# A change to a kernel

A Trainium2 kernel in raw Bass. Each change is traced through the code before it is run; then its result is given, and at the end why.

## The inputs

The reference program's inputs, by name, type and shape:

~~~text
x: float32 [16, 128, 128]
ctx_1024: float32 [16, 77, 128]
g_xattn: float32 [1]
g_ffn: float32 [1]
L0_xattn_Wq: float32 [128, 128]
L0_xattn_Wk: float32 [128, 128]
L0_xattn_Wv: float32 [128, 128]
L0_xattn_gru_wih: float32 [384, 128]
L0_xattn_gru_whh: float32 [384, 128]
L0_xattn_gru_bih: float32 [384]
L0_xattn_gru_bhh: float32 [384]
L0_xattn_slot_norm_w: float32 [128]
L0_xattn_input_norm_w: float32 [128]
L0_ffn_Wg: float32 [128, 8]
L0_ffn_W_in: float32 [8, 128, 512]
L0_ffn_W_out: float32 [8, 256, 128]
~~~

## The kernel

This version passes the check below. Parts that the changes do not touch are left out, as marked.

~~~python
from contextlib import ExitStack
import concourse.bass as bass
from concourse import mybir
F32 = mybir.dt.float32
BF16 = mybir.dt.bfloat16
I32 = mybir.dt.int32
ALU = mybir.AluOpType
ACT = mybir.ActivationFunctionType
AX = mybir.AxisListType
P = 128
D = 128
K = 128
NUM_ITERS = 3
LN_EPS = 1e-5
# ... lines 15 to 17 left out
GB = 4
GN = GB * K
TOPK = 2
def flamingo_block(nc, x, ctx_in, g_xattn, g_ffn, Wq, Wk, Wv, wih, whh, bih, bhh, slot_w, input_w, Wg, W_in, W_out,
                   out):
    B, _, _ = x.shape
    M = ctx_in.shape[1]
    E = Wg.shape[1]
    F = W_out.shape[1]
    G = B // GB
    NS = G * NUM_ITERS
    CAP = -(-TOPK * B * K * 5 // (4 * E))
    CH = CAP // P
    WIN = 2 * CAP
# ... lines 32 to 38 left out
    NCT = [6, 5, 5]
# ... lines 40 to 42 left out
    with ExitStack() as st:
        def sb(name, shape, dt=F32):
            return st.enter_context(nc.sbuf_tensor(name, shape, dt))
# ... lines 46 to 48 left out
        windows = nc.dram_tensor("windows", [E * WIN, ROW], F32, kind="Internal").ap()
        x_tok = sb("x_tok", [P, B, D])
        ctx_tok = sb("ctx_tok", [M, B, D])
        wq_sb = sb("wq_sb", [P, D])
        wk_sb = sb("wk_sb", [P, D])
        wv_sb = sb("wv_sb", [P, D])
        wih_sb = sb("wih_sb", [P, 3, D])
        whh_sb = sb("whh_sb", [P, 3, D])
        wg_sb = sb("wg_sb", [P, E])
        prow = sb("prow", [8, D])
        gts = sb("gts", [P, 2])
        tg = sb("tg", [P, 2])
        win_w = sb("win_w", [P, 2, 2 * F])
        wout_w = sb("wout_w", [P, 2, FC, D])
        ident = sb("ident", [P, P])
# ... lines 64 to 70 left out
        cols = sb("cols", [P, 8])
        hcols = sb("hcols", [P, 6])
        rzb = sb("rzb", [P, 2])
        wvT = sb("wvT", [P, D])
        mT = sb("mT", [P, D])
# ... lines 76 to 82 stand in the diff
        cms = sb("cms", [M, B])
        rstd_c = sb("rstd_c", [M, B])
        st6 = sb("st6", [P, B, 6])
        mv0 = sb("mv0", [P, B, 2])
        vi0 = sb("vi0", [P, B])
# ... lines 88 to 93 stand in the diff
        ssum = sb("ssum", [P, GB])
        sjunk = sb("sjunk", [P, GB, D])
        sms = sb("sms", [P, GB])
        scores = sb("scores", [P, GB, M])
# ... lines 98 to 111 left out
        cand = sb("cand", [P, GN])
        diff = sb("diff", [P, GN])
        gdiff = sb("gdiff", [P, GN])
# ... lines 115 to 123 stand in the diff
        osum = sb("osum", [P, TOPK * E])
        before = sb("before", [P, G + 1, TOPK * E], BF16)
        earg = sb("earg", [P, GB, E])
# ... lines 127 to 129 left out
        nw_i = sb("nw_i", [P, GB], I32)
        nw_y = sb("nw_y", [P, GB])
        nw_t = sb("nw_t", [P, GB])
        prod = sb("prod", [P, GB, TOPK, E])
# ... lines 134 to 156 left out
        bank = [st.enter_context(nc.psum_tensor(f"bank{i}", [P, 512], F32)) for i in range(8)]
        score_ps, turn_ps = bank[0], bank[1]
# ... lines 159 to 161 left out
        names = ("ld_rows ld_wqk ld_wv ld_whh ld_wih ld_wg ld_g consts ident_ok pre_mm pre_act pre_dve cols_ok "
                 "csq_ok csum_ok cms_ok rstdc_ok st0_ok mv0_ok ve0_ok rs0_ok sq0_ok sqe_ok rstd_ready slots0_ok "
                 "hcols_ok biases_ok tg_ok vones_ok "
# ... lines 165 to 171 stand in the diff
        S = {n: sem(n) for n in names}
        ld_share = [sem(f"ld_share{g}") for g in range(G)]
# ... lines 174 to 202 stand in the diff
            sp.wait_ge(S["consts"], 4)
            for e in range(E):
                dst = windows[e * WIN + CAP:(e + 1) * WIN, :].rearrange("(p c) r -> p (c r)", c=CH)
                sp.dma_start(dst, zeros[:]).then_inc(S["zeroed"], 16)
            for g in range(TOPK * G):
                sp.dma_start(shares[g * GN:(g + 1) * GN, :].rearrange("(p c) d -> p (c d)", c=GB),
                             zeros[:, 0:GN]).then_inc(S["prefilled"], 16)
            sp.wait_ge(S["start_ok"], 1)
            sp.wait_ge(S["scattered"], 16 * B * TOPK)
            for e in range(E):
                first = sp.value_load(start[0:1, e:e + 1], min_val=e * WIN, max_val=e * WIN + CAP)
                if e >= 2:
                    sp.wait_ge(S["winT_done"], e - 1)
                    sp.wait_ge(S["gate_ok"], e - 1)
# ... lines 217 to 219 left out
                if e >= 2:
                    sp.wait_ge(S["unit_done"], 2 * FC * (e - 1))
                    sp.dma_start(win_w[:, e % 2, :], W_in[e]).then_inc(S[f"ld_win{e % 2}"], 16)
                    sp.wait_ge(S["outB_done"], e - 1)
                    sp.dma_start(wout_w[:, e % 2], W_out[e].rearrange("(c p) h -> p c h", p=P))\
                        .then_inc(S[f"ld_wout{e % 2}"], 16)
            for k in range(2):
                sp.wait_ge(S[f"shared{k}"], 16 * CH * E // 2)
# ... lines 228 to 233 left out
            for g in range(G):
                sp.wait_ge(S["out_ready"], g + 1)
                sp.dma_start(out[g * GB:(g + 1) * GB].rearrange("b p d -> p b d"),
                             x1[:, g * GB:(g + 1) * GB, :]).then_inc(S["stored"], 16)
            sp.wait_ge(S["stored"], 16 * G)
        @block.gpsimd
        def _(pool):
            pool.memset(neg_half[:], -0.5).then_inc(S["consts"], 1)
            pool.memset(ident[:], 0.0).then_inc(S["ident_ok"], 1)
# ... lines 243 to 248 stand in the diff
                               pattern=[[1, P]], channel_multiplier=-1).then_inc(S["consts"], 1)
            pool.memset(zeros[:], 0.0).then_inc(S["consts"], 1)
# ... lines 251 to 255 left out
                      allow_small_or_imprecise_dtypes=True).then_inc(S["consts"], 1)
            pool.iota(rows_sb[:, :, TOK1], [[P, B]], base=1, channel_multiplier=1,
# ... lines 258 to 279 stand in the diff
                pool.wait_ge(S["rstd_ready"], G + s - 2)
                pool.tensor_scalar(sms[:], ssum[:], 1.0 / D, RMS_EPS, ALU.mult, ALU.add)\
                    .then_inc(S["sms_ready"], 1)
                pool.wait_ge(S["sms_ready"], s - 1)
                pool.wait_ge(S["scores_out"], s)
# ... lines 285 to 290 stand in the diff
                    pool.wait_ge(S["zeroed"], 16 * E)
                for b in range(g * GB, (g + 1) * GB):
                    for k in range(TOPK):
# ... lines 294 to 298 left out
            for e in range(E):
                pool.wait_ge(S["idx_ok"], e + 1)
                if e == 0:
                    pool.wait_ge(S["prefilled"], 16 * TOPK * G)
# ... lines 303 to 309 left out
        def _(act):
            def load_x(g):
                act.dma_start(x_tok[:, g * GB:(g + 1) * GB, :],
                              x[g * GB:(g + 1) * GB].rearrange("b p d -> p b d")).then_inc(ld_x[g], 16)
# ... lines 314 to 326 stand in the diff
                for b in range(g * GB, (g + 1) * GB):
                    act.wait_ge(ld_ctx[0 if b < CT0[1] else 1 if b < CT0[2] else 2], 16)
                    last = nc.scalar.activation(csq[:, b, :], ctx_tok[:, b, :], ACT.Square,
                                                accum_out=csum[:, b:b + 1])
                last.then_inc(S["csum_ok"], 1)
            def take(i):
                what, part, bk, who = jobs[i]
                act.wait_ge(S["pre_mm"], i + 1)
                if what == "ctxT":
                    b0, n = CT0[part], NCT[part]
                    src, dst = bank[bk][:, 0:n * M], ctxT[:, b0:b0 + n, :].rearrange("p b m -> p (b m)")
                elif what == "slots0T":
                    src = bank[bk][:]
                    dst = slotsT[:, part * GB:(part + 1) * GB, :].rearrange("p b k -> p (b k)")
                else:
                    src = bank[bk][:, 0:3 * D]
# ... lines 343 to 358 stand in the diff
                if not isinstance(s, int) or s >= 2:
                    act.wait_ge(S["upd_done"], s - 1)
# ... lines 361 to 374 left out
            def candidate(s):
                act.wait_ge(S["narg_ready"], s + 1)
                if not isinstance(s, int) or s >= 1:
                    act.wait_ge(S["state_ready"], s)
                nc.scalar.activation(cand[:], narg[:], ACT.Tanh, bias=cols[:, 2:3]).then_inc(S["cand_ready"], 1)
            def step(s, g, with_stats=True, with_next=True):
# ... lines 381 to 385 left out
                nc.scalar.activation(updT[:], bank[2][:], ACT.Copy).then_inc(S["updT_out"], 1)
# ... lines 387 to 389 left out
                if not isinstance(s, int) or s >= 1:
                    act.wait_ge(S["rhn_ok"], s)
                nc.scalar.activation(hnb[:], hn_ps[:], ACT.Identity, bias=hcols[:, 5:6], scale=0.5)\
# ... lines 393 to 413 stand in the diff
                last.then_inc(S["rows_ready"], 1)
            def route_exp(g):
# ... lines 416 to 423 stand in the diff
            nc.scalar.activation(tg[:], gts[:], ACT.Tanh).then_inc(S["tg_ok"], 1)
            for s in range(NS - 2):
                step(s, s % G, with_stats=s >= 2)
            step(NS - 2, 2, with_stats=False)
            rows(0)
# ... lines 429 to 437 stand in the diff
                if e >= 2:
                    act.wait_ge(S["unit_done"], 2 * FC * (e - 1))
                nc.scalar.activation(winT[:, e % 2, 0:4 * P], bank[4][:], ACT.Copy)
# ... lines 441 to 457 left out
        def _(pe):
            def prepare(i):
                what, part, bk, who = jobs[i]
                for k in range(i):
                    if jobs[k][2] == bk:
                        pe.wait_ge(*taken(k))
                if what == "params":
                    pe.wait_ge(S["ld_rows"], 64)
                    nc.tensor.transpose(bank[bk][:, 0:8], prow[:], ident[0:8, 0:8])
                    pe.wait_ge(S["ld_wqk"], 32)
                    nc.tensor.matmul(bank[bk][:, 256:384], wk_sb[:], wq_sb[:], start=True, stop=True)
                    pe.wait_ge(S["ld_wv"], 16)
                    last = nc.tensor.transpose(bank[bk][:, 128:256], wv_sb[:], ident[:])
                elif what == "ctxT":
                    pe.wait_ge(S["ident_ok"], 2)
                    pe.wait_ge(ld_ctx[part], 16)
                    for n in range(NCT[part]):
                        last = nc.tensor.transpose(bank[bk][:, n * M:(n + 1) * M], ctx_tok[:, CT0[part] + n, :],
                                                   ident[0:M, 0:M])
                elif what == "slots0T":
                    pe.wait_ge(S["slots0_ok"], part + 1)
# ... lines 479 to 484 stand in the diff
                    b0, n = CT0[part], NCT[part]
                    last = nc.tensor.matmul(bank[bk][:, 0:n * M], mT[:],
                                            ctxT[:, b0:b0 + n, :].rearrange("p b m -> p (b m)"),
                                            start=True, stop=True)
                elif what == "v":
                    pe.wait_ge(*taken(job("params", 0)))
                    last_b = part * GB + GB - 1
                    pe.wait_ge(*taken(job("ctxT", 0 if last_b < CT0[1] else 1 if last_b < CT0[2] else 2)))
                    for j in range(GB):
                        last = nc.tensor.matmul(bank[bk][0:M, j * D:(j + 1) * D], ctxT[:, part * GB + j, :], wvT[:],
                                                start=True, stop=True)
                else:
                    pe.wait_ge(S["ld_" + what[:3]], 16)
                    w = {"whhT": whh_sb, "wihT": wih_sb}[what]
                    for c in range(3):
                        last = nc.tensor.transpose(bank[bk][:, c * D:(c + 1) * D], w[:, c, :], ident[:])
                last.then_inc(S["pre_mm"], 1)
            def score(s, g):
                if not isinstance(s, int) or s >= 1:
                    pe.wait_ge(S["scores_out"], s)
                if not isinstance(s, int) or s >= G:
# ... lines 506 to 512 stand in the diff
                pe.wait_ge(S["scores_out"], s + 1)
                if stats_before is not None:
# ... lines 515 to 518 left out
            def turn_state(s, g):
                pe.wait_ge(S["state_ready"], s + 1)
                for j in range(GB):
                    last = nc.tensor.transpose(turn_ps[:, j * D:(j + 1) * D], slotsT[:, g * GB + j, :], ident[:])
                last.then_inc(S["state_turned"], 1)
# ... lines 524 to 550 left out
            def gates_x(s):
                pe.wait_ge(S["updT_out"], s + 1)
                nc.tensor.matmul(hr_ps[:], wihT[:, 0, :], updT[:], start=False, stop=True).then_inc(S["r_gate"], 1)
                nc.tensor.matmul(hz_ps[:], wihT[:, 1, :], updT[:], start=False, stop=True).then_inc(S["z_gate"], 1)
# ... lines 555 to 580 stand in the diff
                for j in range(1, GB):
                    for k in range(j, GB):
                        nc.tensor.matmul(o[:, k * W:(k + 1) * W], ones_b[:], now[:, (j - 1) * W:j * W],
                                         start=False, stop=False, skip_group_check=True)
# ... lines 585 to 594 stand in the diff
            def step(s, g, stats_before):
# ... lines 596 to 604 left out
            for s in range(NS - 2):
# ... lines 606 to 628 stand in the diff
            def turn_window(e):
# ... lines 630 to 672 left out
        def _(dve):
            def bc(ap, n):
                return ap.unsqueeze(ap.ndim).to_broadcast(list(ap.shape) + [n])
            nc.vector.memset(before[:, 0, :], 0.0).then_inc(S["before_ok"], 1)
            nc.vector.memset(rows_sb[:, :, D + 1:ROW], 0.0).then_inc(S["vones_ok"], 1)
            nc.vector.memset(v_one[:, :, D:D + 1], 1.0).then_inc(S["vones_ok"], 1)
            def norm_x(g):
                dve.wait_ge(ld_x[g], 16)
                for b in range(g * GB, (g + 1) * GB):
                    last = nc.vector.bn_stats(st6[:, b, :], x_tok[:, b, :])
                last.then_inc(S["st0_ok"], 1)
                dve.wait_ge(S["st0_ok"], g + 1)
                for b in range(g * GB, (g + 1) * GB):
                    last = nc.vector.bn_aggr(mv0[:, b, :], st6[:, b, :])
                last.then_inc(S["mv0_ok"], 1)
                c = slice(g * GB, (g + 1) * GB)
                dve.wait_ge(S["mv0_ok"], g + 1)
                nc.vector.tensor_scalar(ve0[:, c], mv0[:, c, 1], LN_EPS, None, ALU.add).then_inc(S["ve0_ok"], 1)
                dve.wait_ge(S["ve0_ok"], g + 1)
                nc.vector.reciprocal(vi0[:, c], ve0[:, c]).then_inc(S["sq0_ok"], 1)
                dve.wait_ge(S["sq0_ok"], 2 * g + 1)
# ... lines 694 to 703 stand in the diff
                        .then_inc(S["cols_ok"], 1)
                    nc.vector.tensor_scalar(mT[:], bank[bk][:, 256:384], cols[:, 7:8], SCALE, ALU.mult, ALU.mult)\
# ... lines 706 to 735 stand in the diff
                nc.vector.tensor_reduce(nmax_raw[:], turn_ps[0:M, :].rearrange("p (b k) -> p b k", k=K), AX.X,
# ... lines 737 to 742 left out
            def norm_probs(s, g):
                dve.wait_ge(S["exp_done"], s + 1)
                nc.vector.reciprocal(zinv[:], zsum[:]).then_inc(S["zinv_ok"], 1)
                dve.wait_ge(S["zinv_ok"], s + 1)
                nc.vector.tensor_tensor(probs[:, g % 2], probs[:, g % 2], bc(zinv[:], K), ALU.mult)\
                    .then_inc(S["probs_ready"], 1)
            def norm_update(s):
                dve.wait_ge(S["upd_done"], s + 1)
                for h in range(2):
                    src = bank[2 + h][:].rearrange("p (b w) -> p b w", w=256)[:, :, D]
# ... lines 753 to 759 left out
                for h in range(2):
                    src = bank[2 + h][:].rearrange("p (b w) -> p b w", w=256)[:, :, 0:D]
# ... lines 762 to 769 left out
            def cand_arg(s):
# ... lines 771 to 774 left out
                nc.vector.tensor_tensor(narg[:], rhn[:], xn_ps[:], ALU.add).then_inc(S["narg_ready"], 1)
            def new_state(s, g):
                state = slotsT[:, g * GB:(g + 1) * GB, :].rearrange("p b k -> p (b k)")
                dve.wait_ge(S["cand_ready"], s + 1)
                nc.vector.tensor_tensor(diff[:], state, cand[:], ALU.subtract).then_inc(S["diff_ok"], 1)
# ... lines 780 to 784 left out
                nc.vector.scalar_tensor_tensor(state, gdiff[:], 0.5, cand[:], ALU.mult, ALU.add)\
                    .then_inc(S["state_ready"], 1)
# ... lines 787 to 800 left out
            def link(ins):
                n_ft[0] += 1
                ins.then_inc(S["ft"], 1)
                dve.wait_ge(S["ft"], n_ft[0])
            def residual(g):
                c = slice(g * GB, (g + 1) * GB)
                dve.wait_ge(S["state_turned"], NS - G + g + 1)
                dve.wait_ge(S["tg_ok"], 2)
# ... lines 809 to 814 stand in the diff
                link(last)
# ... lines 816 to 856 stand in the diff
                link(nc.vector.tensor_reduce(rk, prod[:], AX.X, ALU.add))
                nc.vector.tensor_scalar(far[:], rk, float(CAP), FAR, ALU.is_ge, ALU.mult)
                nc.vector.tensor_tensor(dest_f[:, :, 0], brow[:, :, 0], rk[:, :, 0], ALU.subtract)
                link(nc.vector.scalar_tensor_tensor(dest_f[:, :, 1], rk[:, :, 1], 1.0, brow[:, :, 1], ALU.add,
                                                    ALU.add))
                nc.vector.tensor_tensor(dest[:, c, :], dest_f[:], far[:], ALU.add)
                dve.wait_ge(S["ex_ok"], g + 1)
                link(nc.vector.tensor_reduce(pz[:], ex[:], AX.X, ALU.add))
# ... lines 865 to 879 stand in the diff
            cand_arg(s - 1)
            norm_update(s)
            scale_scores(s + 1, 3)
            residual(0)
# ... lines 884 to 905 stand in the diff
            nc.vector.tensor_tensor(start[:], first_row[:], start_f[:], ALU.subtract)\
                .then_inc(S["start_ok"], 1)
            def expert_rows(e):
# ... lines 909 to 931 left out
                nc.vector.tensor_tensor(idx[:, e % 2, :], m_t[:], m_z[:], ALU.add).then_inc(S["idx_ok"], 1)
                nc.vector.scalar_tensor_tensor(m_g[:, e % 2, :], m_d[:], tg[:, 1:2], m_i[:], ALU.mult, ALU.mult)\
                    .then_inc(S["gate_ok"], 1)
            def take_out(e, h):
# ... lines 936 to 938 left out
                nc.vector.tensor_tensor(y[:, e % 2, c0:c1, :],
                                        bank[6 + h][:, 0:(c1 - c0) * D].rearrange("p (c d) -> p c d", d=D),
                                        bc(m_g[:, e % 2, c0:c1], D), ALU.mult).then_inc(S["y_ready"], 1)
            for e in range(E):
                expert_rows(e)
                for u in range(2 * FC):
# ... lines 945 to 950 left out
                    nc.vector.tensor_tensor(hid[:, e % 2, f, c0:c1], act_a[:, q % 2, 0:c1 - c0],
                                            bank[2 * (q % 2) + 1][:, 0:c1 - c0], ALU.mult).then_inc(S["hid_done"], 1)
# ... lines 953 to 981 left out
~~~

## The check

Each version is built for the chip and then run in the instruction-level simulator with its race detector on. The run must end, and the outputs must be finite and agree with the reference within bounds. A version can fail by a data race, a semaphore race, a deadlock, NaN or inf, wrong values, a read of memory that it has not written, or a refusal by the build. The simulator fills memory that was never written with NaN and refuses most reads of bytes that still belong to an earlier tile. The race detector takes semaphore waits and drains, with what follows from them, as order. Queue order serves between TensorE's matmuls and transposes, except in the row-tile case below; on another engine it does not order a compute instruction's write after an earlier compute instruction's read, whatever the distance. It also counts as data races, when nothing orders them, two engines on one PSUM bank and 32-partition quadrant, reads included; two matmuls from different row tiles of one tiling mode into one bank and quadrant; and two Pool instructions in which different Q7 cores both read or both write the same 16 partitions, the cores being counted from each operand's start partition. A wait on an engine's compute instruction covers its earlier compute instructions. Most reads of SBUF or PSUM bytes last written under another tensor's name are refused, padding included.

## Change 1, to the kernel above

~~~diff
--- before.py
+++ after.py
@@ -76,7 +76,7 @@
         wihT = sb("wihT", [P, 3, D])
         whhT = sb("whhT", [P, 3, D])
         ctxT = sb("ctxT", [P, B, M])
-        score_w = sb("score_w", [P, B, M])
+        score_w = sb("score_w", [P, B, M + E])
         v_one = sb("v_one", [M, B, D + 1])
         csq = sb("csq", [M, B, D])
         csum = sb("csum", [M, B])
@@ -88,6 +88,7 @@
         ve0 = sb("ve0", [P, B])
         rs0 = sb("rs0", [P, B])
         sq0 = sb("sq0", [P, B])
+        std0 = sb("std0", [P, B])
         slots0 = sb("slots0", [P, B, D])
         slotsT = sb("slotsT", [P, B, K])
         rstd = sb("rstd", [P, B])
@@ -115,9 +116,11 @@
         x1 = sb("x1", [P, B, D])
         rows_sb = sb("rows_sb", [P, B, ROW])
         mv1 = sb("mv1", [P, B, 2])
-        ve1 = sb("ve1", [P, GB])
+        ve1 = sb("ve1", [P, G, GB])
         rs1 = sb("rs1", [P, B])
-        rowsT = sb("rowsT", [P, GN])
+        centre = sb("centre", [P, P])
+        xw = sb("xw", [P, B, E])
+        logit = sb("logit", [P, GB, E])
         srt = sb("srt", [P, GB, E])
         who = sb("who", [P, GB, E], mybir.dt.uint32)
         oh = sb("oh", [P, 2, GB, TOPK, E], BF16)
@@ -165,7 +168,7 @@
                  "upd_done upd_out updT_done updT_out state_turned stats_sum sms_ready scores_done scores_out "
                  "scoresT_done nmaxraw_ok nmax_ready exp_done zinv_ok probs_ready asum_ok ainv_ok hn_done hn_out "
                  "r_gate z_gate n_gate r_done z_done rhn_ok narg_ready cand_ready diff_ok gdiff_ok state_ready "
-                 "x1_ready st1_ok mv1_ok ve1_ok rs1_ok rows_ready rowsT_done rowsT_out lg_done ft earg_ok ex_ok "
+                 "x1_ready st1_ok mv1_ok ve1_ok rs1_ok rows_ready lg_done logit_ok centre_ok wgc_ok std0_ok xw_ok nmr_ok ft earg_ok ex_ok "
                  "oh_ok before_ok rank_out rank_done dest_ok cnt_done start_ok zeroed prefilled scattered "
                  "win_read0 win_read1 winT_done winT_out unit_done gelu_done hid_done outA_done outB_done "
                  "moe idx_ok gate_ok y_ready shared0 shared1 sum_ok out_ready stored ld_win0 ld_win1 ld_wout0 ld_wout1 tf").split()
@@ -174,29 +177,36 @@
         ld_ctx = [sem(f"ld_ctx{c}") for c in range(3)]
         ld_x = [sem(f"ld_x{g}") for g in range(G)]
         block = st.enter_context(nc.Block())
-        jobs = [("ctxT", 0, 1, "act"), ("slots0T", 0, 4, "act"), ("params", 0, 0, "dve"), ("score_w", 0, 5, "dve"),
-                ("ctxT", 1, 2, "act"), ("ctxT", 2, 3, "act"), ("v", 0, 6, "dve"), ("slots0T", 1, 7, "act"),
-                ("whhT", 0, 4, "act"), ("wihT", 0, 5, "act"), ("v", 1, 6, "dve"), ("score_w", 1, 2, "dve"),
-                ("slots0T", 2, 3, "act"), ("v", 2, 7, "dve"), ("score_w", 2, 4, "dve"), ("v", 3, 5, "dve"),
-                ("slots0T", 3, 6, "act")]
-        FIRST = 9
+        jobs = [("ctxT", 0, 1, "act"), ("params", 0, 0, "dve"), ("slots0T", 0, 4, "act"), ("score_w", 0, 5, "dve"),
+                ("ctxT", 1, 2, "act"), ("ctxT", 2, 3, "act"), ("router", 0, 6, "dve"), ("v", 0, 7, "dve"),
+                ("slots0T", 1, 4, "act"), ("whhT", 0, 5, "act"), ("wihT", 0, 6, "act"), ("v", 1, 2, "dve"),
+                ("score_w", 1, 3, "dve"), ("slots0T", 2, 4, "act"), ("v", 2, 7, "dve"), ("score_w", 2, 5, "dve"),
+                ("v", 3, 6, "dve"), ("slots0T", 3, 4, "act")]
+        FIRST = 7
         def taken(i):
             return S["pre_" + jobs[i][3]], sum(j[3] == jobs[i][3] for j in jobs[:i + 1])
         def job(what, part):
             return [j[:2] for j in jobs].index((what, part))
         @block.sync
         def _(sp):
-            for c in range(3):
+            def load_ctx(c):
                 c0, n = CT0[c], NCT[c]
                 sp.dma_start(ctx_tok[:, c0:c0 + n, :], ctx_in[c0:c0 + n].rearrange("b m d -> m b d"))\
                     .then_inc(ld_ctx[c], 16)
-                if c == 0:
-                    sp.dma_start(wk_sb[:], Wk).then_inc(S["ld_wqk"], 16)
-                    sp.dma_start(wq_sb[:], Wq).then_inc(S["ld_wqk"], 16)
-                    sp.dma_start(wv_sb[:], Wv).then_inc(S["ld_wv"], 16)
+            load_ctx(0)
+            sp.dma_start(wk_sb[:], Wk).then_inc(S["ld_wqk"], 16)
+            sp.dma_start(wq_sb[:], Wq).then_inc(S["ld_wqk"], 16)
+            for i, v in enumerate((slot_w, input_w)):
+                sp.dma_start(prow[6 + i:7 + i, :], v.rearrange("(a p) -> a p", a=1)).then_inc(S["ld_rows"], 16)
+            sp.dma_start(wv_sb[:], Wv).then_inc(S["ld_wv"], 16)
+            sp.dma_start(wg_sb[:], Wg).then_inc(S["ld_wg"], 16)
+            load_ctx(1)
+            load_ctx(2)
             sp.dma_start(whh_sb[:], whh.rearrange("(c p) d -> p c d", p=P)).then_inc(S["ld_whh"], 16)
             sp.dma_start(wih_sb[:], wih.rearrange("(c p) d -> p c d", p=P)).then_inc(S["ld_wih"], 16)
-            sp.dma_start(wg_sb[:], Wg).then_inc(S["ld_wg"], 16)
+            for i, v in enumerate((g_xattn, g_ffn)):
+                sp.dma_start(gts[:, i:i + 1], v.rearrange("(a b) -> a b", a=1).to_broadcast([P, 1]))\
+                    .then_inc(S["ld_g"], 16)
             for e in range(2):
                 sp.dma_start(win_w[:, e, :], W_in[e]).then_inc(S[f"ld_win{e}"], 16)
                 sp.dma_start(wout_w[:, e], W_out[e].rearrange("(c p) h -> p c h", p=P)).then_inc(S[f"ld_wout{e}"], 16)
@@ -243,6 +253,8 @@
             pool.wait_ge(S["ident_ok"], 1)
             pool.affine_select(out=ident[:], in_=ident[:], compare_op=ALU.not_equal, fill=1.0, base=0,
                                pattern=[[-1, P]], channel_multiplier=1).then_inc(S["ident_ok"], 1)
+            pool.wait_ge(S["ident_ok"], 2)
+            pool.tensor_scalar(centre[:], ident[:], -1.0 / D, None, ALU.add).then_inc(S["centre_ok"], 1)
             pool.memset(ones_b[:], 1.0).then_inc(S["consts"], 1)
             pool.wait_ge(S["consts"], 2)
             pool.affine_select(out=tri[:], in_=ones_b[:], compare_op=ALU.is_gt, fill=0.0, base=0,
@@ -258,22 +270,31 @@
                       allow_small_or_imprecise_dtypes=True).then_inc(S["consts"], 1)
             def power(dst, src, n, done):
                 pool.tensor_tensor(dst, src, neg_half[0:dst.shape[0], 0:n], ALU.pow).then_inc(done, 1)
-            for g in range(G):
+            def rstd_x(g):
+                pool.wait_ge(S["ve0_ok"], g + 1)
+                power(rs0[:, g * GB:(g + 1) * GB], ve0[:, g * GB:(g + 1) * GB], GB, S["rs0_ok"])
+            def rstd_slots(g):
+                pool.wait_ge(S["sqe_ok"], g + 1)
+                power(rstd[:, g * GB:(g + 1) * GB], sq0[:, g * GB:(g + 1) * GB], GB, S["rstd_ready"])
+            def rstd_ctx(g):
                 c = slice(g * GB, (g + 1) * GB)
-                pool.wait_ge(S["ve0_ok"], g + 1)
-                power(rs0[:, c], ve0[:, c], GB, S["rs0_ok"])
-                pool.wait_ge(S["rs0_ok"], g + 1)
-                for b in range(g * GB, (g + 1) * GB):
-                    last = pool.tensor_scalar(slots0[:, b, :], x_tok[:, b, :], mv0[:, b, 0:1], rs0[:, b:b + 1],
-                                              ALU.subtract, ALU.mult)
-                last.then_inc(S["slots0_ok"], 1)
                 pool.wait_ge(S["csum_ok"], g + 1)
                 pool.tensor_scalar(cms[:, c], csum[:, c], 1.0 / D, RMS_EPS, ALU.mult, ALU.add)\
                     .then_inc(S["cms_ok"], 1)
                 pool.wait_ge(S["cms_ok"], g + 1)
                 power(rstd_c[:, c], cms[:, c], GB, S["rstdc_ok"])
-                pool.wait_ge(S["sqe_ok"], g + 1)
-                power(rstd[:, c], sq0[:, c], GB, S["rstd_ready"])
+            rstd_x(0)
+            rstd_slots(0)
+            rstd_x(1)
+            rstd_ctx(0)
+            rstd_slots(1)
+            rstd_x(2)
+            rstd_ctx(1)
+            rstd_x(3)
+            rstd_slots(2)
+            rstd_ctx(2)
+            rstd_slots(3)
+            rstd_ctx(3)
             def step(s, g):
                 c = slice((g - 2) % G * GB, (g - 2) % G * GB + GB)
                 pool.wait_ge(S["stats_sum"], s - 1)
@@ -285,6 +306,9 @@
                 power(rstd[:, c], sms[:], GB, S["rstd_ready"])
             for s in range(2, NS - 2):
                 step(s, s % G)
+            for g in range(2):
+                pool.wait_ge(S["ve1_ok"], g + 1)
+                power(rs1[:, g * GB:(g + 1) * GB], ve1[:, g, :], GB, S["rs1_ok"])
             def place(g):
                 pool.wait_ge(S["dest_ok"], g + 1)
                 if g == 0:
@@ -314,13 +338,8 @@
             load_x(0)
             for i, v in enumerate((bih, bhh)):
                 act.dma_start(prow[3 * i:3 * i + 3, :], v.rearrange("(c p) -> c p", p=D)).then_inc(S["ld_rows"], 16)
-            for i, v in enumerate((slot_w, input_w)):
-                act.dma_start(prow[6 + i:7 + i, :], v.rearrange("(a p) -> a p", a=1)).then_inc(S["ld_rows"], 16)
             for g in range(1, G):
                 load_x(g)
-            for i, v in enumerate((g_xattn, g_ffn)):
-                act.dma_start(gts[:, i:i + 1], v.rearrange("(a b) -> a b", a=1).to_broadcast([P, 1]))\
-                    .then_inc(S["ld_g"], 16)
             act.wait_ge(S["consts"], 1)
             nc.scalar.activation(tg[:, 0:1], neg_half[:, 0:1], ACT.Exp).then_inc(S["tg_ok"], 1)
             def context_squares(g):
@@ -343,16 +362,11 @@
                     dst = {"whhT": whhT, "wihT": wihT}[what][:].rearrange("p c d -> p (c d)")
                 nc.scalar.activation(dst, src, ACT.Copy).then_inc(S["pre_act"], 1)
             context_squares(0)
-            take(0)
-            take(1)
+            for i in (0, 2, 4, 5):
+                take(i)
             context_squares(1)
-            take(4)
-            take(5)
-            take(7)
-            take(8)
-            take(9)
-            context_squares(2)
-            context_squares(3)
+            for i in (8, 9):
+                take(i)
             def exps(s, g):
                 par = g % 2
                 act.wait_ge(S["nmax_ready"], s + 1)
@@ -393,21 +407,14 @@
                     .then_inc(S["hn_out"], 1)
                 if with_next:
                     exps(s + 1, (g + 1) % G)
-                else:
-                    rows_out(0)
                 act.wait_ge(S["r_gate"], s + 1)
                 nc.scalar.activation(tr[:], hr_ps[:], ACT.Tanh, bias=rzb[:, 0:1], scale=0.5).then_inc(S["r_done"], 1)
                 act.wait_ge(S["z_gate"], s + 1)
                 if not isinstance(s, int) or s >= 1:
                     act.wait_ge(S["gdiff_ok"], s)
                 nc.scalar.activation(tz[:], hz_ps[:], ACT.Tanh, bias=rzb[:, 1:2], scale=0.5).then_inc(S["z_done"], 1)
-            def rows_out(g):
-                act.wait_ge(S["rowsT_done"], g + 1)
-                if g:
-                    act.wait_ge(S["lg_done"], g)
-                nc.scalar.activation(rowsT[:], bank[0][:], ACT.Copy).then_inc(S["rowsT_out"], 1)
             def rows(g):
-                act.wait_ge(S["rs1_ok"], g + 1)
+                act.wait_ge(S["nmr_ok"], g + 1)
                 for b in range(g * GB, (g + 1) * GB):
                     last = nc.scalar.activation(rows_sb[:, b, 0:D], x1[:, b, :], ACT.Identity,
                                                 bias=nmr[:, b:b + 1], scale=rs1[:, b:b + 1])
@@ -416,8 +423,11 @@
                 act.wait_ge(S["earg_ok"], g + 1)
                 nc.scalar.activation(ex[:], earg[:], ACT.Exp).then_inc(S["ex_ok"], 1)
             exps(0, 0)
-            take(12)
-            take(16)
+            take(10)
+            context_squares(2)
+            context_squares(3)
+            take(13)
+            take(17)
             act.wait_ge(S["biases_ok"], 1)
             act.wait_ge(S["ld_g"], 32)
             act.wait_ge(S["tg_ok"], 1)
@@ -429,9 +439,10 @@
             step(NS - 1, 3, with_stats=False, with_next=False)
             route_exp(0)
             candidate(NS - 1)
-            for g in range(1, G):
+            rows(1)
+            route_exp(1)
+            for g in range(2, G):
                 rows(g)
-                rows_out(g)
                 route_exp(g)
             def turn_out(e):
                 act.wait_ge(S["winT_done"], e + 1)
@@ -479,6 +490,10 @@
                     for j in range(GB):
                         last = nc.tensor.transpose(bank[bk][:, j * K:(j + 1) * K], slots0[:, part * GB + j, :],
                                                    ident[:])
+                elif what == "router":
+                    pe.wait_ge(S["ld_wg"], 16)
+                    pe.wait_ge(S["centre_ok"], 1)
+                    last = nc.tensor.matmul(bank[bk][:, 0:E], centre[:], wg_sb[:], start=True, stop=True)
                 elif what == "score_w":
                     pe.wait_ge(*taken(job("params", 0)))
                     pe.wait_ge(*taken(job("ctxT", part)))
@@ -506,7 +521,7 @@
                     pe.wait_ge(S["state_ready"], s - G + 1)
                 for j in range(GB):
                     b = g * GB + j
-                    last = nc.tensor.matmul(score_ps[:, j * M:(j + 1) * M], slotsT[:, b, :], score_w[:, b, :],
+                    last = nc.tensor.matmul(score_ps[:, j * (M + E):(j + 1) * (M + E)], slotsT[:, b, :], score_w[:, b, :],
                                             start=True, stop=True)
                 last.then_inc(S["scores_done"], 1)
             def turn_scores(s, stats_before):
@@ -555,26 +570,22 @@
                 if not isinstance(s, int) or s >= 1:
                     pe.wait_ge(S["narg_ready"], s)
                 nc.tensor.matmul(xn_ps[:], wihT[:, 2, :], updT[:], start=True, stop=True).then_inc(S["n_gate"], 1)
-            def turn_rows(g):
-                pe.wait_ge(S["rows_ready"], g + 1)
+            def logits(g):
+                pe.wait_ge(S["state_ready"], NS - G + g + 1)
+                pe.wait_ge(S["scores_out"], NS)
                 if g:
-                    pe.wait_ge(S["rowsT_out"], g)
+                    pe.wait_ge(S["logit_ok"], g)
                 for j in range(GB):
-                    last = nc.tensor.transpose(bank[0][:, j * P:(j + 1) * P], rows_sb[:, g * GB + j, 0:D], ident[:])
-                last.then_inc(S["rowsT_done"], 1)
-            def logits(g):
-                pe.wait_ge(S["rowsT_out"], g + 1)
-                if g:
-                    pe.wait_ge(S["rank_out"], g)
-                for j in range(GB):
-                    last = nc.tensor.matmul(bank[3][:, j * E:(j + 1) * E], rowsT[:, j * P:(j + 1) * P], wg_sb[:],
-                                            start=True, stop=True)
+                    last = nc.tensor.matmul(bank[0][:, 384 + j * E:384 + (j + 1) * E], slotsT[:, g * GB + j, :],
+                                            score_w[:, 0, M:M + E], start=True, stop=True)
                 last.then_inc(S["lg_done"], 1)
             def ranks(g):
                 W = TOPK * E
-                o = bank[3][:, 256:256 + GB * W]
+                o = bank[3][:, 0:GB * W]
                 now = oh[:, g % 2].rearrange("p t k e -> p (t k e)")
                 pe.wait_ge(S["before_ok"], g + 1)
+                if g:
+                    pe.wait_ge(S["rank_out"], g)
                 pe.wait_ge(S["oh_ok"], g + 1)
                 nc.tensor.matmul(o, ones_b[:], before[:, g, :].unsqueeze(1).to_broadcast([P, GB, W]),
                                  start=True, stop=False)
@@ -585,10 +596,13 @@
                 nc.tensor.matmul(o, tri[:], now, start=False, stop=True).then_inc(S["rank_done"], 1)
             for i in range(FIRST):
                 prepare(i)
+            pe.wait_ge(*taken(job("slots0T", 0)))
+            pe.wait_ge(*taken(job("router", 0)))
             score(0, 0)
-            prepare(FIRST)
+            for i in range(FIRST, FIRST + 3):
+                prepare(i)
             turn_scores(0, None)
-            for i in range(FIRST + 1, len(jobs)):
+            for i in range(FIRST + 3, len(jobs)):
                 prepare(i)
             pe.wait_ge(*taken(len(jobs) - 1))
             pe.wait_ge(*taken(job("v", 3)))
@@ -606,23 +620,24 @@
                 step(s, s % G, (S["stats_sum"], s - 1) if s >= 2 else None)
             step(NS - 2, 2, (S["x1_ready"], 1))
             s, g = NS - 1, 3
+            logits(0)
             update(s, g)
             turn_state(s - 2, 1)
             turn_update(s)
             gate_hn(s, g)
-            pe.wait_ge(S["ld_wg"], 16)
-            turn_rows(0)
             gates_h(s, g)
-            logits(0)
             gates_x(s)
             ranks(0)
-            for g in range(1, G):
-                if g + 1 < G:
-                    pe.wait_ge(S["x1_ready"], g + 1)
-                    turn_state(NS - G + g + 1, g + 1)
-                turn_rows(g)
-                logits(g)
-                ranks(g)
+            logits(1)
+            pe.wait_ge(S["x1_ready"], 2)
+            turn_state(NS - 2, 2)
+            logits(2)
+            ranks(1)
+            logits(3)
+            pe.wait_ge(S["x1_ready"], 3)
+            turn_state(NS - 1, 3)
+            ranks(2)
+            ranks(3)
             pe.wait_ge(S["before_ok"], G + 1)
             nc.tensor.matmul(bank[7][:, 0:E], ones_b[:], before[:, G, 0:E], start=True, stop=True)\
                 .then_inc(S["cnt_done"], 1)
@@ -694,10 +709,21 @@
                 nc.vector.tensor_tensor(vi0[:, c], vi0[:, c], mv0[:, c, 1], ALU.mult).then_inc(S["sq0_ok"], 1)
                 dve.wait_ge(S["sq0_ok"], 2 * g + 2)
                 nc.vector.tensor_scalar(sq0[:, c], vi0[:, c], RMS_EPS, None, ALU.add).then_inc(S["sqe_ok"], 1)
+            def apply_x(g):
+                dve.wait_ge(S["rs0_ok"], g + 1)
+                for b in range(g * GB, (g + 1) * GB):
+                    last = nc.vector.tensor_scalar(slots0[:, b, :], x_tok[:, b, :], mv0[:, b, 0:1], rs0[:, b:b + 1],
+                                                   ALU.subtract, ALU.mult)
+                last.then_inc(S["slots0_ok"], 1)
+                c = slice(g * GB, (g + 1) * GB)
+                nc.vector.tensor_tensor(std0[:, c], ve0[:, c], rs0[:, c], ALU.mult).then_inc(S["std0_ok"], 1)
             def take(i):
                 what, part, bk, who = jobs[i]
                 dve.wait_ge(S["pre_mm"], i + 1)
-                if what == "params":
+                if what == "router":
+                    nc.vector.tensor_copy(score_w[:, :, M:M + E], bank[bk][:, 0:E].unsqueeze(1)
+                                          .to_broadcast([P, B, E])).then_inc(S["pre_dve"], 1)
+                elif what == "params":
                     nc.vector.tensor_copy(cols[:], bank[bk][:, 0:8]).then_inc(S["cols_ok"], 1)
                     dve.wait_ge(S["cols_ok"], 1)
                     nc.vector.tensor_scalar(wvT[:], bank[bk][:, 128:256], cols[:, 7:8], None, ALU.mult)\
@@ -706,30 +732,25 @@
                         .then_inc(S["pre_dve"], 1)
                 elif what == "score_w":
                     b0, n = CT0[part], NCT[part]
-                    nc.vector.tensor_scalar(score_w[:, b0:b0 + n, :].rearrange("p b m -> p (b m)"),
-                                            bank[bk][:, 0:n * M], cols[:, 6:7], None, ALU.mult)\
-                        .then_inc(S["pre_dve"], 1)
+                    nc.vector.tensor_scalar(score_w[:, b0:b0 + n, 0:M],
+                                            bank[bk][:, 0:n * M].rearrange("p (b m) -> p b m", m=M), cols[:, 6:7],
+                                            None, ALU.mult).then_inc(S["pre_dve"], 1)
                 else:
                     c = slice(part * GB, (part + 1) * GB)
                     dve.wait_ge(S["rstdc_ok"], part + 1)
                     nc.vector.tensor_tensor(v_one[:, c, 0:D], bank[bk][0:M, :].rearrange("p (b d) -> p b d", d=D),
                                             bc(rstd_c[:, c], D), ALU.mult).then_inc(S["pre_dve"], 1)
-            norm_x(0)
-            take(2)
-            take(3)
-            nc.vector.tensor_scalar(hcols[:], cols[:, 0:6], 0.5, None, ALU.mult).then_inc(S["hcols_ok"], 1)
-            norm_x(1)
-            dve.wait_ge(S["hcols_ok"], 1)
-            nc.vector.tensor_tensor(rzb[:], hcols[:, 0:2], hcols[:, 3:5], ALU.add).then_inc(S["biases_ok"], 1)
-            dve.wait_ge(S["rstdc_ok"], 1)
-            take(6)
-            dve.wait_ge(S["vones_ok"], 2)
             def scale_scores(s, g):
                 dve.wait_ge(S["scores_done"], s + 1)
                 dve.wait_ge(S["rstd_ready"], s + 1)
                 if not isinstance(s, int) or s >= 1:
                     dve.wait_ge(S["scoresT_done"], s)
-                nc.vector.tensor_tensor(scores[:], score_ps[:, 0:GB * M].rearrange("p (b m) -> p b m", m=M),
+                src = score_ps[:, 0:GB * (M + E)].rearrange("p (b m) -> p b m", m=M + E)
+                if isinstance(s, int) and s < G:
+                    dve.wait_ge(S["std0_ok"], s + 1)
+                    nc.vector.tensor_tensor(xw[:, g * GB:(g + 1) * GB, :], src[:, :, M:M + E],
+                                            bc(std0[:, g * GB:(g + 1) * GB], E), ALU.mult).then_inc(S["xw_ok"], 1)
+                nc.vector.tensor_tensor(scores[:], src[:, :, 0:M],
                                         bc(rstd[:, g * GB:(g + 1) * GB], M), ALU.mult).then_inc(S["scores_out"], 1)
             def neg_max(s, g):
                 dve.wait_ge(S["scoresT_done"], s + 1)
@@ -809,6 +830,8 @@
                 nc.vector.scalar_tensor_tensor(x1[:, c, :].rearrange("p b d -> p (b d)"), turn_ps[:], tg[:, 0:1],
                                                x_tok[:, c, :].rearrange("p b d -> p (b d)"), ALU.mult, ALU.add)\
                     .then_inc(S["x1_ready"], 1)
+            def moments(g):
+                c = slice(g * GB, (g + 1) * GB)
                 dve.wait_ge(S["x1_ready"], g + 1)
                 for b in range(g * GB, (g + 1) * GB):
                     last = nc.vector.bn_stats(st6[:, b, :], x1[:, b, :])
@@ -816,41 +839,61 @@
                 for b in range(g * GB, (g + 1) * GB):
                     last = nc.vector.bn_aggr(mv1[:, b, :], st6[:, b, :])
                 link(last)
-                link(nc.vector.tensor_scalar(ve1[:], mv1[:, c, 1], LN_EPS, None, ALU.add))
-                link(nc.vector.tensor_scalar(nw_i[:], ve1[:].bitcast(I32), 1, None, ALU.logical_shift_right))
+                nc.vector.tensor_scalar(ve1[:, g, :], mv1[:, c, 1], LN_EPS, None, ALU.add).then_inc(S["ve1_ok"], 1)
+            def rstd_newton(g):
+                dve.wait_ge(S["ve1_ok"], g + 1)
+                v = ve1[:, g, :]
+                link(nc.vector.tensor_scalar(nw_i[:], v.bitcast(I32), 1, None, ALU.logical_shift_right))
                 link(nc.vector.tensor_scalar(nw_y[:].bitcast(I32), nw_i[:], -1.0, float(0x5F3759DF), ALU.mult, ALU.add))
                 for i in range(3):
                     link(nc.vector.tensor_tensor(nw_t[:], nw_y[:], nw_y[:], ALU.mult))
-                    link(nc.vector.scalar_tensor_tensor(nw_t[:], nw_t[:], -0.5, ve1[:], ALU.mult, ALU.mult))
-                    dst = rs1[:, c] if i == 2 else nw_y[:]
-                    link(nc.vector.scalar_tensor_tensor(dst, nw_t[:], 1.5, nw_y[:], ALU.add, ALU.mult))
+                    link(nc.vector.scalar_tensor_tensor(nw_t[:], nw_t[:], -0.5, v, ALU.mult, ALU.mult))
+                    dst = rs1[:, g * GB:(g + 1) * GB] if i == 2 else nw_y[:]
+                    last = nc.vector.scalar_tensor_tensor(dst, nw_t[:], 1.5, nw_y[:], ALU.add, ALU.mult)
+                    if i < 2:
+                        link(last)
+                last.then_inc(S["rs1_ok"], 1)
+            def shift(g):
+                c = slice(g * GB, (g + 1) * GB)
+                dve.wait_ge(S["rs1_ok"], g + 1)
                 nc.vector.scalar_tensor_tensor(nmr[:, c], mv1[:, c, 0], -1.0, rs1[:, c], ALU.mult, ALU.mult)\
-                    .then_inc(S["rs1_ok"], 1)
+                    .then_inc(S["nmr_ok"], 1)
             def choose(g):
                 q = g % 2
                 dve.wait_ge(S["lg_done"], g + 1)
                 dve.wait_ge(S["consts"], 8)
+                dve.wait_ge(S["xw_ok"], g + 1)
+                nc.vector.scalar_tensor_tensor(logit[:], bank[0][:, 384:384 + GB * E]
+                                               .rearrange("p (t e) -> p t e", e=E), tg[:, 0:1],
+                                               xw[:, g * GB:(g + 1) * GB, :], ALU.mult, ALU.add)\
+                    .then_inc(S["logit_ok"], 1)
+                dve.wait_ge(S["logit_ok"], g + 1)
                 for j in range(GB):
-                    last = nc.vector.max(srt[:, j, :], bank[3][:, j * E:(j + 1) * E])
+                    last = nc.vector.max(srt[:, j, :], logit[:, j, :])
                 link(last)
                 for j in range(GB):
-                    last = nc.vector.max_index(who[:, j, :], srt[:, j, :], bank[3][:, j * E:(j + 1) * E])
+                    last = nc.vector.max_index(who[:, j, :], srt[:, j, :], logit[:, j, :])
                 link(last)
                 nc.vector.tensor_tensor(oh[:, q], eid[:].unsqueeze(1).unsqueeze(1).to_broadcast([P, GB, TOPK, E]),
                                         bc(who[:, :, 0:TOPK], E), ALU.is_equal).then_inc(S["oh_ok"], 1)
-                nc.vector.tensor_tensor(earg[:], srt[:], srt[:, :, 0:1].to_broadcast([P, GB, E]), ALU.subtract)\
-                    .then_inc(S["earg_ok"], 1)
+                nc.vector.tensor_tensor(earg[:], srt[:], srt[:, :, 0:1].to_broadcast([P, GB, E]), ALU.subtract)
                 nc.vector.tensor_scalar(brow[:], who[:, :, 0:TOPK], float(WIN), CAP - 1.0, ALU.mult, ALU.add)
                 dve.wait_ge(S["oh_ok"], g + 1)
                 link(nc.vector.tensor_reduce(osum[:], oh[:, q].rearrange("p t k e -> p (k e) t"), AX.X, ALU.add))
                 nc.vector.tensor_tensor(before[:, g + 1, :], before[:, g, :], osum[:], ALU.add)\
                     .then_inc(S["before_ok"], 1)
                 nc.vector.tensor_copy(rows_sb[:, g * GB:(g + 1) * GB, EX1], who[:, :, 1])
+            def scale_logits(g):
+                dve.wait_ge(S["oh_ok"], g + 1)
+                dve.wait_ge(S["rs1_ok"], g + 1)
+                dve.wait_ge(S["before_ok"], g + 2)
+                nc.vector.tensor_tensor(earg[:], earg[:], bc(rs1[:, g * GB:(g + 1) * GB], E), ALU.mult)\
+                    .then_inc(S["earg_ok"], 1)
             def route(g):
                 c = slice(g * GB, (g + 1) * GB)
                 rk = rows_sb[:, c, RK:RK + TOPK]
                 dve.wait_ge(S["rank_done"], g + 1)
-                nc.vector.tensor_tensor(prod[:], oh[:, g % 2], bank[3][:, 256:256 + GB * TOPK * E]
+                nc.vector.tensor_tensor(prod[:], oh[:, g % 2], bank[3][:, 0:GB * TOPK * E]
                                         .rearrange("p (t k e) -> p t k e", k=TOPK, e=E), ALU.mult)\
                     .then_inc(S["rank_out"], 1)
                 dve.wait_ge(S["rank_out"], g + 1)
@@ -865,15 +908,30 @@
                 link(nc.vector.reciprocal(pz[:], pz[:]))
                 nc.vector.tensor_tensor(rows_sb[:, c, PR:PR + TOPK], ex[:, :, 0:TOPK], bc(pz[:], TOPK), ALU.mult)\
                     .then_inc(S["dest_ok"], 1)
+            norm_x(0)
+            norm_x(1)
+            apply_x(0)
+            take(1)
+            take(3)
+            take(6)
+            apply_x(1)
             scale_scores(0, 0)
             norm_x(2)
+            dve.wait_ge(S["rstdc_ok"], 1)
             neg_max(0, 0)
+            dve.wait_ge(S["vones_ok"], 2)
+            take(7)
             norm_x(3)
-            take(10)
+            apply_x(2)
+            norm_probs(0, 0)
             take(11)
-            norm_probs(0, 0)
-            for i in (13, 14, 15):
+            take(12)
+            nc.vector.tensor_scalar(hcols[:], cols[:, 0:6], 0.5, None, ALU.mult).then_inc(S["hcols_ok"], 1)
+            apply_x(3)
+            for i in (14, 15, 16):
                 take(i)
+            dve.wait_ge(S["hcols_ok"], 1)
+            nc.vector.tensor_tensor(rzb[:], hcols[:, 0:2], hcols[:, 3:5], ALU.add).then_inc(S["biases_ok"], 1)
             for s in range(NS - 2):
                 step(s, s % G)
             s, g = NS - 2, 2
@@ -884,22 +942,39 @@
             neg_max(s + 1, 3)
             new_state(s - 1, 1)
             norm_probs(s + 1, 3)
+            moments(0)
             reset_gate(s)
             s, g = NS - 1, 3
             cand_arg(s - 1)
+            choose(0)
             norm_update(s)
+            residual(1)
+            shift(0)
+            scale_logits(0)
             new_state(s - 1, 2)
-            residual(1)
-            choose(0)
+            moments(1)
             reset_gate(s)
             cand_arg(s)
             route(0)
             new_state(s, 3)
-            for g in range(1, G):
-                choose(g)
-                route(g)
-                if g + 1 < G:
-                    residual(g + 1)
+            shift(1)
+            choose(1)
+            scale_logits(1)
+            residual(2)
+            route(1)
+            moments(2)
+            rstd_newton(2)
+            shift(2)
+            choose(2)
+            scale_logits(2)
+            residual(3)
+            route(2)
+            moments(3)
+            rstd_newton(3)
+            shift(3)
+            choose(3)
+            scale_logits(3)
+            route(3)
             dve.wait_ge(S["cnt_done"], 1)
             link(nc.vector.tensor_copy(cnt[:], bank[7][:, 0:E]))
             link(nc.vector.tensor_scalar(start_f[:], cnt[:], float(CAP), None, ALU.min))
~~~

### Trace

1. Hunks in order.
 - Buffers: `score_w` widens to `M + E`; `std0`, `centre`, `xw` and `logit` are new; `ve1` becomes `[P, G, GB]`; `rowsT` goes.
 - Semaphores: `rowsT_done`/`rowsT_out` go; `logit_ok centre_ok wgc_ok std0_ok xw_ok nmr_ok` come.
 - `jobs` is reordered with a `router` job in bank 6, `FIRST = 7`; the small loads move to SP.
 - Pool: makes `centre`, reorders the rstd work, drops `slots0`, adds `rs1` for g = 0, 1.
 - ACT: loses `rows_out`; takes are reordered; `rows` waits `nmr_ok`.
 - PE: `router`, wider scores, logits in bank 0 columns 384 up, ranks in bank 3 from column 0, new tail order.
 - DVE: `apply_x`, the router take, `xw`, `moments`, `rstd_newton`, `shift`, `scale_logits`, a new prologue and a new tail.

2. Algebra. `centre` is I - 1/D, so the router gives centred Wg. Scores for s < G use `slots0` = (x - mean)·rs0. Times `std0` = ve0·ve0^-0.5, this is x·centre·Wg. Adding `tg[:, 0:1]` times state·centre·Wg gives the logits before rs1. That factor is positive, so the top two stay, and `scale_logits` applies it to the differences. Values agree up to rounding.

3. Shapes. Six context tiles fit one bank, so M ≤ 85; the 8-wide `max` fills `srt` of width E, so E = 8. Four score outputs end by 4·93 = 372; logits occupy 384..415. The PSUM reads are one per DVE instruction. The router copy repeats its source only. Space shrinks: `rowsT` frees 2048 bytes against under 2 KiB added. Four more semaphores are a small growth.

4. Job banks: 0→1, 1→0, 2→4, 3→5, 4→2, 5→3, 6→6, 7→7, 8→4, 9→5, 10→6, 11→2, 12→3, 13→4, 14→7, 15→5, 16→6, 17→4. ACT takes 0,2,4,5,8,9,10,13,17 and DVE takes 1,3,6,7,11,12,14,15,16, matching the owners. `prepare` waits for every earlier taker of the bank.

5. Does `score(0, 0)` read ready data? It waits for `taken(2)` (pre_act 2) and `taken(6)` (pre_dve 3), which covers params out of bank 0, score_w part 0 (b 0..5) and the router columns. Later scores follow the waits on job 17 and job 16, the last of each engine.

6. Prologue cycle? DVE: norm_x(0), norm_x(1), apply_x(0) need Pool's rs0_ok 1. Takes 1, 3, 6 need PE jobs 0..6; job 2 has slots0_ok 1. `ld_rows` 64 comes from two ACT and two SP loads. PE then runs score(0,0) and jobs 7, 8 (slots0_ok 2, from apply_x(1), before scale_scores(0)) and 9. ACT takes 8 and 9, then exps(0,0). `neg_max(0, 0)` has scoresT_done 1; rstdc_ok 1 comes from csum_ok 1. Take 11 needs rstdc_ok 2, from csum_ok 2, issued before ACT's take 8. Job 13 needs slots0_ok 3; apply_x(2) precedes take 11. Take 14 needs csum_ok 3: context_squares(2) follows take 10, and job 10 needs pre_dve 3 and ld_wih 16. Job 17 needs slots0_ok 4; apply_x(3) precedes take 14. No cycle.

7. Tail, NS = 12. ACT's `rows(0)` now waits nmr_ok 1 before step 11. Does DVE's shift(0) depend on ACT's step 11? Before it stand cand_arg(10), choose(0), norm_update(11) and residual(1). choose(0) needs lg_done 1; PE's `logits(0)` needs state_ready 9 and scores_out 12, both earlier on DVE. norm_update(11) needs update(11), on probs_ready 12. residual(1) needs state_turned 10 from turn_state(9, 1), right after update(11). Pool gives rs1_ok 1 after moments(0). The printed lines need nothing from ACT's step 11; new_state(10, 2), which needs candidate(10), comes after scale_logits(0). The inner lines of PE's step and update are left out.

8. choose(0) now precedes norm_update(11), whose reads touch bank 3. Can `ranks(0)` overwrite it on the strength of oh_ok 1 alone? Ranks(0) follows gates_x(11), which waits updT_out 12. That copy follows the transpose of the update normalised by DVE; the transpose's own wait is left out, but it must consume that output. Bank 3 is clear by that chain.

9. Later rounds. PE: ranks(0), logits(1), x1_ready 2, turn_state(10), logits(2), ranks(1), logits(3), x1_ready 3, turn_state(11), ranks(2), ranks(3). logits(2) needs logit_ok 2 from choose(1), which DVE reaches after route(0) (rank_done 1, ex_ok 1) and new_state(11). residual(2) needs state_turned 11, before logits(2). route(1) needs rank_done 2; ranks(1) has oh_ok 2 and rank_out 1. residual(3) needs state_turned 12; logits(3) has logit_ok 3 from choose(2), already issued. It runs through.

10. Bank 0: scale_scores' two reads end with scores_out, and each later logits waits logit_ok g. The MoE phase follows before_ok 5, raised after logit(3) was read. Bank 1: turn_state(10) waits x1_ready 2 and turn_state(11) waits x1_ready 3.

11. Removing turn_rows breaks rows_ready → logits → dest_ok. Can `place(g)` scatter rows before ACT writes them? `route(g)` waits ex_ok g+1, and ACT's `route_exp(g)` follows `rows(g)`; a wait on it covers the earlier activations. dest_ok carries this on, for g = 0 and 1 as for 2 and 3.

12. Same-engine hazards. earg: the multiply waits before_ok g+2, later than the subtract; choose(g+1) writes earg after route(g) waited ex_ok. `ex` is rewritten only after earg_ok g+2, behind route(g)'s reads. `who`: the EX1 copy is covered by rank_out in route(g) before the next max_index. `logit` reads are linked. `oh[:, 0]` is rewritten after rank_done 1. Newton's last op is covered by the rs1_ok wait in shift.

13. `rs1_ok` has two incrementers: Pool gives 1 and 2, DVE 3 and 4. shift(1) waits for 2 before rstd_newton(2) increments, so no wait has two sources. xw_ok, std0_ok and nmr_ok are each raised by DVE alone.

14. Weighing: no fault found. The riskiest new access is the scatter of `rows_sb`, closed by `dve.wait_ge(S["ex_ok"], g + 1)`; next is the bank 3 write in ranks(0), closed through updT_out 12. What remains is a hidden wait in the left-out PE lines, or a near tie in the top two flipped by the new rounding. The forecast is a pass.

Verdict before the run: it passes the check (chance of passing: 83 in 100).

### Result

The version passed the check.

## Why change 1 passed

A near version failed with a data race:

~~~text
RaceCondition: Single-core race (core 0)
READ(slotsT) without proper synchronization with prior op WRITE(slotsT) which is Activation instruction #13, but this READ is only synchronized with Activation instructions through #12.
Prior Instruction I-624 : ACT Activation wait:S[pre_mm]>=3 out=[dt.float32@slotsT_set:[[2048, 128], [1, 512]]] in=[dt.float32@bank4_set:[[512, 128], [1, 512]], 0, 1, 0] func=ActivationFunctionType.Copy  update:S[pre_act]++1
[cut]
~~~

From that version to this one:

~~~diff
--- before.py
+++ after.py
@@ -439,6 +439,6 @@
             step(NS - 1, 3, with_stats=False, with_next=False)
             route_exp(0)
+            candidate(NS - 1)
             rows(1)
-            candidate(NS - 1)
             route_exp(1)
             for g in range(2, G):
@@ -597,4 +597,6 @@
             for i in range(FIRST):
                 prepare(i)
+            pe.wait_ge(*taken(job("slots0T", 0)))
+            pe.wait_ge(*taken(job("router", 0)))
             score(0, 0)
             for i in range(FIRST, FIRST + 3):
@@ -916,4 +918,5 @@
             scale_scores(0, 0)
             norm_x(2)
+            dve.wait_ge(S["rstdc_ok"], 1)
             neg_max(0, 0)
             dve.wait_ge(S["vones_ok"], 2)
~~~

The weakest place is the first read of `slotsT`. `score(0, 0)` has no internal wait at s = 0, and no job of the new `range(FIRST)` reuses bank 4 or waits on a slots0T take. Job 3 waits only for pre_act 1, while the copy for job 2 raises pre_act to 2.

The near version lacked `pe.wait_ge(*taken(job("slots0T", 0)))`. Its message fits: I-624 waits `pre_mm` >= 3, which is job 2, writes `slotsT` from bank 4 and is Activation #13, with the reader covered only through #12. The reader is likely the first matmul of `score(0, 0)`. The companion wait for the router gives pre_dve 3 and so covers `score_w`.

Before the change, FIRST was 9 and job 8 reused bank 4, so its `prepare` waited for that copy. The deciding rule, from the check's text, is that only semaphore waits and drains, with what follows from them, order two engines.

The order `candidate(NS - 1)` then `rows(1)` matters too. `rows(1)` waits nmr_ok 2 from `shift(1)`, behind `new_state(s, 3)`, which waits cand_ready 12. The other order closes a cycle in the code; not run on its own.

On a chip. No chip run of this version is shown, and a pass in the simulator leaves that open.

The trace in hindsight. The forecast was right. Step 5 decided it: "pre_act 2" and "pre_dve 3" are exactly what the two waits added on PE before `score(0, 0)` give. Recounted: net four semaphores, 1776 bytes added against 2048 freed, logits in columns 384 to 415. Step 9's "It runs through" leaves out that ACT must issue `candidate(NS - 1)` before `rows(1)`; the order printed supports the claim. Steps 7 and 8 rested partly on left-out lines of PE's step and update, as the trace said. The pass settles the doubts about a hidden wait and a near tie, for this test in the simulator only.

To carry over. When a preparation list is reordered and its cut point moved, recount which take each first read relied on through bank reuse, and find an explicit wait for each. When work on a queue gains a new wait, check that nothing behind it on that queue feeds that wait.
